# A change to a kernel

A Trainium2 kernel in Tile for eight cores. Each change is traced through the code before it is run; then its result is given, and at the end why.

## The inputs

From the reference program:

~~~python
kernel_name = 'mk_decoder_postln_d1_seqx_r4_7a6ce6'
~~~

The reference program's inputs, by name, type and shape, before any split over the cores:

~~~text
x: bfloat16 [4, 512, 256]
ctx_1024: bfloat16 [4, 512, 256]
L0_attn_Wq: bfloat16 [256, 256]
L0_attn_bq: bfloat16 [256]
L0_attn_Wk: bfloat16 [256, 256]
L0_attn_bk: bfloat16 [256]
L0_attn_Wv: bfloat16 [256, 256]
L0_attn_bv: bfloat16 [256]
L0_attn_Wo: bfloat16 [256, 256]
L0_attn_bo: bfloat16 [256]
L0_xattn_Wq: bfloat16 [256, 256]
L0_xattn_bq: bfloat16 [256]
L0_xattn_Wk: bfloat16 [256, 256]
L0_xattn_bk: bfloat16 [256]
L0_xattn_Wv: bfloat16 [256, 256]
L0_xattn_bv: bfloat16 [256]
L0_xattn_Wo: bfloat16 [256, 256]
L0_xattn_bo: bfloat16 [256]
L0_ffn_gate_w: bfloat16 [256, 8]
L0_ffn_gate_b: bfloat16 [8]
L0_ffn_w1: bfloat16 [8, 256, 1024]
L0_ffn_b1: bfloat16 [8, 1024]
L0_ffn_w2: bfloat16 [8, 1024, 256]
L0_ffn_b2: bfloat16 [8, 256]
L0_ffn_ws1: bfloat16 [256, 1024]
L0_ffn_bs1: bfloat16 [1024]
L0_ffn_ws2: bfloat16 [1024, 256]
L0_ffn_bs2: bfloat16 [256]
~~~

## The kernel

This version passes the check below.

~~~python
import ml_dtypes
import numpy as np
from contextlib import ExitStack
import concourse.bass as bass
from concourse import mybir
from concourse.masks import make_identity
from concourse.libnrt import PhysicalAddress, get_dma_mask_from_physical, logical_to_physical_core_id
F32 = mybir.dt.float32
BF = mybir.dt.bfloat16
U32 = mybir.dt.uint32
AF = mybir.ActivationFunctionType
ALU = mybir.AluOpType
AX = mybir.AxisListType
PE = mybir.EngineType.PE
ACT = mybir.EngineType.Activation
SP = mybir.EngineType.SP
DVE = mybir.EngineType.DVE
POOL = mybir.EngineType.Pool
NEG = -1e30
LIMIT = 8 * 128 + 7.0
def input_shard_spec():
    return {
        "x": (("core_a", "core_b"), None, None),
        "ctx_1024": (("core_a", "core_b"), None, None),
    }
def _const_bf():
    k = np.arange(128)[:, None]
    q = np.arange(128)[None, :]
    utri = (k <= q).astype(np.float32)
    ones = np.ones((128, 128), np.float32)
    iota = np.tile(np.arange(1, 129, dtype=np.float32)[None, :], (128, 1))
    iota8 = np.tile(np.arange(8, dtype=np.float32)[None, :], (128, 1))
    even = ((np.arange(128) // 16) % 2 == 0).astype(np.float32)[:, None]
    slot = np.arange(1, 129, dtype=np.float32)[:, None]
    return np.concatenate([utri, ones, iota, iota8, even, 1.0 - even, slot], axis=1).astype(ml_dtypes.bfloat16)
def _const_mask():
    m = np.zeros((2, 128, 4, 256), np.float32)
    p = np.arange(128)
    for h in range(2):
        for t in range(2):
            qpos = ((3 - t) if h else t) * 128 + p
            for kb in range(4):
                kpos = kb * 128 + p
                m[h, :, kb, t * 128:(t + 1) * 128] = np.where(kpos[:, None] > qpos[None, :], NEG, 0.0)
    return m.reshape(2, 128, 1024).astype(ml_dtypes.bfloat16)
def kernel(tc, ins, outs):
    nc = tc.nc
    out = outs[0]
    V, S, T, G, P = nc.vector, nc.scalar, nc.tensor, nc.gpsimd, nc.sync
    cb_d = nc.inline_tensor(_const_bf(), name="cbf")
    cm_d = nc.inline_tensor(_const_mask(), name="cmask")
    with ExitStack() as es:
        sb = es.enter_context(tc.sbuf_pool(name="sb", bufs=1))
        wk = es.enter_context(tc.sbuf_pool(name="wk", bufs=2))
        order = ExitStack()
        es.enter_context(order)
        order.enter_context(tc.manual_schedule(engines={PE, ACT, SP}))
        dve_order = ExitStack()
        es.enter_context(dve_order)
        pools = ExitStack()
        cur = {}
        def phase(name, n_big, n_sm):
            pools.close()
            cur["p"] = pools.enter_context(tc.psum_pool(name=name, bufs=1, reuse_waits="tile"))
            cur["n"] = (n_big, n_sm)
        def sm(name, dt=F32):
            return cur["p"].tile([128, 512 if dt is F32 else 1024], dt, name=name, tag="sm", bufs=cur["n"][1])
        def big(name):
            return cur["p"].tile([128, 2, 512], F32, name=name, tag="big", bufs=cur["n"][0])
        phase("psA", 0, 8)
        x = ins["x"]
        ctx = ins["ctx_1024"]
        def wview(key):
            return ins[key].rearrange("(c p) n -> p c n", p=128)
        def wtile(nm):
            return sb.tile([128, 2, 256], BF, name=nm)
        zz = sb.tile([128, 512], BF, name="zz")
        V.memset(zz[:], 0.0)
        orow = sb.tile([128, 520], BF, name="orow")
        V.memset(orow[:], 0.0)
        b2 = sb.tile([128, 256], BF, name="b2")
        V.memset(b2[:], 0.0)
        Cbz = sb.tile([128, 2, 128], BF, name="Cbz")
        V.memset(Cbz[:], 0.0)
        V.memset(Cbz[:, :, 16:17], 1.0)
        def warm(n, w=512, tile=None):
            pz = sm("pz") if tile is None else tile
            for _ in range(n):
                T.matmul(pz[:, 0:w], lhsT=zz[:, 0:128], rhs=zz[:, 0:w], start=True, stop=True, skip_group_check=True)
        for i in range(3):
            warm(2)
        warm(1, 256)
        xs = sb.tile([128, 4, 256], BF, name="xs")
        ident = sb.tile([128, 128], BF, name="ident")
        for h, eng in enumerate((P, S)):
            eng.dma_start(out=xs[:, 2 * h:2 * h + 2], in_=x[0, h * 256:(h + 1) * 256, :].rearrange("(t p) n -> p t n", p=128))
        wk1, wq1, wv1, wo1 = wtile("wk1"), wtile("wq1"), wtile("wv1"), wtile("wo1")
        S.dma_start(out=wq1[:], in_=wview("L0_attn_Wq"))
        S.dma_start(out=wk1[:], in_=wview("L0_attn_Wk"))
        S.preload_act_table_set("natural_log_exp_and_others")
        brow1 = [sb.tile([n, 128], BF, name=f"brow1_{n}") for n in (4, 2)]
        def brow_load(i):
            key = ("L0_attn_bk", "L0_attn_bq", "L0_attn_bv")[i]
            dst = brow1[1][:, :] if i == 2 else brow1[0][2 * i:2 * i + 2, :]
            P.dma_start(out=dst, in_=ins[key].rearrange("(a b) -> a b", b=128))
        brow_load(1)
        brow_load(0)
        h_t = T.partition_id() % 2
        h_g = G.partition_id() % 2
        mask = sb.tile([128, 4, 256], BF, name="mask")
        G.dma_start(out=mask[:], in_=cm_d[bass.ds(h_g, 1), :, :].rearrange("a p (k n) -> (a p) k n", k=4))
        make_identity(nc, ident[:])
        P.dma_start(out=wv1[:], in_=wview("L0_attn_Wv"))
        brow_load(2)
        P.dma_start(out=wo1[:], in_=wview("L0_attn_Wo"))
        cs = sb.tile([128, 4, 256], BF, name="cs")
        P.dma_start(out=cs[:], in_=ctx[0, :, :].rearrange("(t p) n -> p t n", p=128))
        cb = sb.tile([128, 395], BF, name="cb")
        utri = cb[:, 0:128]
        ones = cb[:, 128:256]
        iota = cb[:, 256:384]
        iota8 = cb[:, 384:392]
        xw = sb.tile([128, 4, 2, 256], BF, name="xw")
        for i, key in enumerate(("L0_xattn_Wk", "L0_xattn_Wv", "L0_xattn_Wq", "L0_xattn_Wo")):
            P.dma_start(out=xw[:, i], in_=wview(key))
            if i == 1:
                P.dma_start(out=cb[:], in_=cb_d[:, :])
        brow2 = sb.tile([76, 128], BF, name="brow2")
        r = 0
        brofs = {}
        for key, n in (("L0_xattn_bk", 2), ("L0_xattn_bq", 2), ("L0_ffn_bs1", 8)):
            G.dma_start(out=brow2[r:r + n, :], in_=ins[key].rearrange("(a b) -> a b", b=128))
            brofs[key] = r
            r += n
        G.dma_start(out=brow2[r:r + 64, :], in_=ins["L0_ffn_b1"].rearrange("e (a b) -> (e a) b", b=128))
        brofs["L0_ffn_b1"] = r
        nb2 = r + 64
        xo = sb.tile([128, 2, 256], BF, name="xo")
        for t in range(2):
            G.dma_start(out=xo[:, t, :], in_=x[0, bass.ds(h_g * ((3 - 2 * t) * 128) + t * 128, 128), :])
        bo_b = sb.tile([128, 256], BF, name="bo_b")
        G.dma_start(out=bo_b[:], in_=ins["L0_attn_bo"].rearrange("(a n) -> a n", a=1).to_broadcast([128, 256]))
        for i, key in enumerate(("L0_xattn_bv", "L0_xattn_bo", "L0_ffn_gate_b")):
            n = 8 if i == 2 else 256
            G.dma_start(out=orow[0:1, i * 256:i * 256 + n], in_=ins[key].rearrange("(a b) -> a b", a=1))
        G.dma_start(out=b2[16:17, :], in_=ins["L0_ffn_bs2"].rearrange("(a b) -> a b", a=1))
        gw = sb.tile([128, 2, 8], BF, name="gw")
        P.dma_start(out=gw[:], in_=wview("L0_ffn_gate_w"))
        P.dma_start(out=b2[0:8, :], in_=ins["L0_ffn_b2"][:, :])
        ws1 = sb.tile([128, 2, 1024], BF, name="ws1")
        ws2 = sb.tile([128, 8, 256], BF, name="ws2")
        w1a = sb.tile([128, 8, 2, 1024], BF, name="w1a")
        w2a = sb.tile([128, 8, 8, 256], BF, name="w2a")
        w1 = [w1a[:, e] for e in range(8)]
        w2 = [w2a[:, e] for e in range(8)]
        def moe_weight_loads(after):
            V.tensor_copy(out=ws1[0:1, 0, 0:1], in_=after)
            P.dma_start(out=ws1[:], in_=wview("L0_ffn_ws1"))
            P.dma_start(out=ws2[:], in_=ins["L0_ffn_ws2"].rearrange("(m p) n -> p m n", p=128))
            for e2 in range(3):
                expert_weight_loads(e2)
        def expert_weight_loads(e2):
            pair = slice(2 * e2, 2 * e2 + 2)
            P.dma_start(out=w1a[:, pair], in_=ins["L0_ffn_w1"][pair].rearrange("e (c p) n -> p e c n", p=128))
            P.dma_start(out=w2a[:, pair], in_=ins["L0_ffn_w2"][pair].rearrange("e (m p) n -> p e m n", p=128))
        eps = sb.tile([128, 1], F32, name="eps")
        V.memset(eps[:], 1e-5)
        recv = sb.tile([128, 2, 2, 4, 256], BF, name="recv")
        V.memset(recv[:], 0.0)
        VE = sb.tile([128, 4, 257], BF, name="VE")
        V.memset(VE[:, :, 256:257], 1.0)
        V2 = sb.tile([128, 3, 16, 17], BF, name="V2")
        V.memset(V2[:, :, :, 16:17], 1.0)
        eo = sb.tile([128, 3], F32, name="eo")
        xob = sb.tile([128, 2, 256], F32, name="xob")
        G.tensor_tensor(out=xob[:], in0=xo[:], in1=bo_b[:].unsqueeze(1).to_broadcast([128, 2, 256]), op=ALU.add)
        xT = sb.tile([128, 2, 512], BF, name="xT")
        for h in range(2):
            pts = [sm("pt_x", BF)] * 2 if h == 0 else [sm("pt_x", BF) for c in range(2)]
            for c in range(2):
                for t in range(2):
                    o = c * 256 + t * 128
                    T.transpose(pts[c][:, o:o + 128], xs[:, 2 * h + t, c * 128:(c + 1) * 128], ident[:])
            dst = xT[:, :, h * 256:(h + 1) * 256]
            if h == 0:
                V.tensor_copy(out=dst, in_=pts[0][:, 0:512].rearrange("p (c n) -> p c n", c=2))
            else:
                V.tensor_copy(out=dst[:, 0], in_=pts[0][:, 0:256])
                S.copy(out=dst[:, 1], in_=pts[1][:, 256:512])
        bcol1 = sb.tile([128, 6], F32, name="bcol1")
        def bias_columns(i):
            pt = sm("pt_b1", BF)
            n = 4 - 2 * i
            T.transpose(pt[:, 0:n], brow1[i][:, :], ident[0:n, 0:n])
            V.tensor_copy(out=bcol1[:, 4 * i:4 * i + n], in_=pt[:, 0:n])
        bias_columns(0)
        KT = sb.tile([128, 2, 512], BF, name="KT")
        QT = sb.tile([128, 2, 256], BF, name="QT")
        VT = sb.tile([128, 2, 512], BF, name="VT")
        def project_k(h):
            pks = [sm("pk") for m in range(2)]
            cols = slice(h * 256, (h + 1) * 256)
            for m in range(2):
                for c in range(2):
                    T.matmul(pks[m][:, 0:256], lhsT=wk1[:, c, m * 128:(m + 1) * 128], rhs=xT[:, c, cols],
                             start=c == 0, stop=c == 1)
            V.tensor_scalar(out=KT[:, 0, cols], in0=pks[0][:, 0:256], scalar1=bcol1[:, 0:1], scalar2=None, op0=ALU.add)
            S.activation(out=KT[:, 1, cols], in_=pks[1][:, 0:256], func=AF.Identity, bias=bcol1[:, 1:2])
        def project_v(m):
            pk = sm("pv")
            for c in range(2):
                T.matmul(pk[:], lhsT=wv1[:, c, m * 128:(m + 1) * 128], rhs=xT[:, c, :], start=c == 0, stop=c == 1)
            if m == 0:
                V.tensor_scalar(out=VT[:, 0, :], in0=pk[:], scalar1=bcol1[:, 4:5], scalar2=None, op0=ALU.add)
            else:
                S.activation(out=VT[:, 1, :], in_=pk[:], func=AF.Identity, bias=bcol1[:, 5:6])
        def blk(t):
            return h_t * ((3 - 2 * t) * 128) + t * 128
        for m in range(2):
            pq = sm("pq")
            for t in range(2):
                for c in range(2):
                    T.matmul(pq[:, t * 128:(t + 1) * 128], lhsT=wq1[:, c, m * 128:(m + 1) * 128],
                             rhs=xT[:, c, bass.ds(blk(t), 128)], start=c == 0, stop=c == 1)
            if m == 0:
                V.tensor_scalar(out=QT[:, 0, :], in0=pq[:, 0:256], scalar1=bcol1[:, 2:3], scalar2=None, op0=ALU.add)
            else:
                S.activation(out=QT[:, 1, :], in_=pq[:, 0:256], func=AF.Identity, bias=bcol1[:, 3:4])
        project_k(0)
        bias_columns(1)
        project_k(1)
        PT = sb.tile([128, 4, 256], BF, name="PT")
        for kb in range(4):
            if kb % 2 == 0:
                project_v(kb // 2)
                sc = sm("sc")
            o = sc[:, (kb % 2) * 256:(kb % 2) * 256 + 256]
            for m in range(2):
                T.matmul(o, lhsT=KT[:, m, kb * 128:(kb + 1) * 128], rhs=QT[:, m, :], start=m == 0, stop=False)
            T.matmul(o, lhsT=ident[:], rhs=mask[:, kb, :], start=False, stop=True)
            if kb % 2:
                S.activation(out=PT[:, kb - 1:kb + 1, :].rearrange("p k n -> p (k n)"), in_=sc[:], func=AF.Exp,
                             scale=1.0 / 16)
        cT = sb.tile([128, 2, 384], BF, name="cT")
        xwT = sb.tile([128, 4, 2, 256], BF, name="xwT")
        K2 = [sb.tile([128, 2, 384], BF, name=f"K2_{par}") for par in range(2)]
        bcol = sb.tile([128, nb2], F32, name="bcol")
        def bc(key, i):
            o = brofs[key] + i
            return bcol[:, o:o + 1]
        def xw_transpose(i, eng, later=False):
            pt = sm("pt_w", BF)
            for ec in range(2):
                for fc in range(2):
                    o = ec * 256 + fc * 128
                    T.transpose(pt[:, o:o + 128], xw[:, i, fc, ec * 128:(ec + 1) * 128], ident[:])
            def evac():
                (V.tensor_copy if eng is V else S.copy)(out=xwT[:, i].rearrange("p c n -> p (c n)"), in_=pt[:, 0:512])
            if later:
                return evac
            evac()
        for t in range(4):
            pv = sm("pv2")
            for m in range(2):
                T.matmul(pv[:, 0:256], lhsT=VT[:, m, t * 128:(t + 1) * 128], rhs=wo1[:, m, :], start=m == 0, stop=m == 1)
            (S.copy if t % 2 else V.tensor_copy)(out=VE[:, t, 0:256], in_=pv[:, 0:256])
        for c in range(2):
            pt = sm("pt_c", BF)
            for t in range(3):
                T.transpose(pt[:, t * 128:(t + 1) * 128],
                            cs[:].rearrange("p t n -> p (t n)")[:, bass.ds(2 * blk(t) + c * 128, 128)], ident[:])
            V.tensor_copy(out=cT[:, c, :], in_=pt[:, 0:384])
        def ln_moments(xin, pfx):
            st = wk.tile([128, 6], F32, name="st", tag=f"st{pfx}")
            V.bn_stats(out=st[:], in_=xin)
            mv = wk.tile([128, 2], F32, name="mv", tag=f"mv{pfx}")
            V.bn_aggr(out=mv[:], in_=st[:])
            return mv
        def ln_rstd(mv, pfx):
            ln = wk.tile([128, 1], F32, name="ln", tag=f"ln{pfx}")
            S.activation(out=ln[:], in_=mv[:, 1:2], func=AF.Ln, bias=eps[:])
            rs = wk.tile([128, 1], F32, name="rs", tag=f"rs{pfx}")
            S.activation(out=rs[:], in_=ln[:], func=AF.Exp, scale=-0.5)
            return rs
        def ln_stats(xin, pfx):
            mv = ln_moments(xin, pfx)
            return mv, ln_rstd(mv, pfx)
        def ln_apply(eng, o, xin, mv, rs):
            eng.tensor_scalar(out=o, in0=xin, scalar1=mv[:, 0:1], scalar2=rs[:], op0=ALU.subtract, op1=ALU.mult)
        x1f = sb.tile([128, 2, 256], F32, name="x1f")
        x1l = sb.tile([128, 2, 256], BF, name="x1l")
        x1b = sb.tile([128, 2, 256], BF, name="x1b")
        rsum = sb.tile([128, 66], F32, name="rsum")
        def self_pv(probs):
            po = sm("po")
            for k in range(4):
                T.matmul(po[:, 0:257], lhsT=probs(k), rhs=VE[:, k, :], start=k == 0, stop=k == 3)
            return po
        def self_norm(q, po, ri, eng):
            xp, mv = self_moments([po], [ri], [q])[0]
            self_apply(q, xp, mv, ln_rstd(mv, "a"), eng)
        def self_moments(po, ri, qs):
            n = range(len(po))
            xp = [wk.tile([128, 256], F32, name="xp") for i in n]
            st = [wk.tile([128, 6], F32, name="st", tag="sta") for i in n]
            mv = [wk.tile([128, 2], F32, name="mv", tag="mva") for i in n]
            def recip(i):
                V.reciprocal(out=ri[i], in_=po[i][:, 256:257])
            recip(0)
            for i, q in zip(n, qs):
                V.scalar_tensor_tensor(out=xp[i][:], in0=po[i][:, 0:256], scalar=ri[i], in1=xob[:, q, :], op0=ALU.mult,
                                       op1=ALU.add)
                if i:
                    V.bn_aggr(out=mv[i - 1][:], in_=st[i - 1][:])
                if i + 1 < len(po):
                    recip(i + 1)
                V.bn_stats(out=st[i][:], in_=xp[i][:])
            V.bn_aggr(out=mv[-1][:], in_=st[-1][:])
            return list(zip(xp, mv))
        def self_apply(q, xp, mv, rs, eng):
            ln_apply(V, x1b[:, q, :], xp[:], mv, rs)
            ln_apply(eng, x1f[:, q, :], xp[:], mv, rs)
            eng.tensor_tensor(out=x1l[:, q, :], in0=x1f[:, q, :], in1=x1b[:, q, :], op=ALU.subtract)
        def k2_proj(m):
            pk = sm("pk2")
            for c in range(2):
                T.matmul(pk[:, 0:384], lhsT=xwT[:, 0, c, m * 128:(m + 1) * 128], rhs=cT[:, c, :], start=c == 0, stop=c == 1)
            return pk
        def k2_evac(m, pk, pars=range(2)):
            for par in pars:
                S.activation(out=K2[par][:, m, :], in_=pk[:, 0:384], func=AF.Identity, scale=eo[:, par:par + 1],
                             bias=bkeo[:, 2 * par + m:2 * par + m + 1])
        dve_order.enter_context(tc.manual_schedule(engines={DVE}))
        pt = sm("pt_b", BF)
        T.transpose(pt[:, 0:nb2], brow2[:, :], ident[0:nb2, 0:nb2])
        V.tensor_copy(out=bcol[:], in_=pt[:, 0:nb2])
        V.tensor_copy(out=eo[:], in_=cb[:, 392:395])
        xw_transpose(0, S)
        assert brofs["L0_xattn_bk"] == 0
        pos = [self_pv(lambda k, q=q: PT[:, k, q * 128:(q + 1) * 128]) for q in range(2)]
        xw_transpose(1, S)
        xw_transpose(2, S)
        pk2 = [k2_proj(0), k2_proj(1)]
        xw3_evac = xw_transpose(3, V, later=True)
        xm = self_moments(pos, [rsum[:, 64 + q:65 + q] for q in range(2)], range(2))
        bkeo = sb.tile([128, 4], F32, name="bkeo")
        for par in range(2):
            V.tensor_scalar(out=bkeo[:, 2 * par:2 * par + 2], in0=bcol[:, 0:2], scalar1=eo[:, par:par + 1], scalar2=None,
                            op0=ALU.mult)
        moe_weight_loads(bcol[0:1, 0:1])
        xw3_evac()
        rs1 = [ln_rstd(mv, "a") for _, mv in xm]
        for q in range(2):
            self_apply(q, *xm[q], rs1[q], G)
        k2_evac(0, pk2[0])
        pv3 = [sm("pv3"), sm("pv3")]
        def v2_proj(t):
            o = pv3[t // 2][:, (t % 2) * 256:(t % 2) * 256 + 256]
            for c in range(2):
                T.matmul(o, lhsT=cT[:, c, t * 128:(t + 1) * 128], rhs=xwT[:, 1, c, :], start=c == 0, stop=False)
            T.matmul(o, lhsT=ones, rhs=orow[:, 0:256], start=False, stop=True)
        v2_proj(0)
        v2_proj(1)
        v2_proj(2)
        S.copy(out=V2[:, 0:2, :, 0:16], in_=pv3[0][:].rearrange("p (t h d) -> p t h d", d=16, t=2))
        k2_evac(1, pk2[1], [0])
        def transpose256(src, name, pool=sb, fill=None):
            dst = pool.tile([128, 2, 256], BF, name=name)
            for t in range(2):
                pt = sm("pt_" + name, BF)
                for c in range(2):
                    T.transpose(pt[:, c * 128:(c + 1) * 128], src[:, t, c * 128:(c + 1) * 128], ident[:])
                V.tensor_copy(out=dst[:, :, t * 128:(t + 1) * 128], in_=pt[:, 0:256].rearrange("p (c n) -> p c n", c=2))
                if fill is not None:
                    warm(1, 256, fill)
            return dst
        Q2 = [sb.tile([128, 256], BF, name=f"Q2_{m}") for m in range(2)]
        def project_q2(x1T):
            for m in range(2):
                pq = sm("pq2")
                for c in range(2):
                    T.matmul(pq[:, 0:256], lhsT=xwT[:, 2, c, m * 128:(m + 1) * 128], rhs=x1T[:, c, :], start=c == 0, stop=c == 1)
                if m == 0:
                    V.tensor_scalar(out=Q2[m][:], in0=pq[:, 0:256], scalar1=bc("L0_xattn_bq", m), scalar2=None, op0=ALU.add)
                else:
                    S.activation(out=Q2[m][:], in_=pq[:, 0:256], func=AF.Identity, bias=bc("L0_xattn_bq", m))
        x1T = transpose256(x1b, "x1T")
        V.tensor_copy(out=V2[:, 2, :, 0:16], in_=pv3[1][:, 0:256].rearrange("p (h d) -> p h d", d=16))
        project_q2(x1T)
        V.tensor_scalar(out=K2[1][:, 1, :], in0=pk2[1][:, 0:384], scalar1=bc("L0_xattn_bk", 1), scalar2=eo[:, 1:2],
                        op0=ALU.add, op1=ALU.mult)
        dve_order.close()
        phase("psB", 2, 2)
        units = []
        for c in range(2):
            units += [("own", c, par, gp) for par in range(2) for gp in range(2)]
            if c == 0:
                units += [("nbr", 0, 0, gp) for gp in range(2)]
        pps = {}
        AC = {}
        def scores(u):
            kind, c, par, gp = units[u]
            s2 = big("sc2")
            if kind == "own":
                for gi in range(2):
                    g = gp * 2 + gi
                    rows = slice(32 * g, 32 * g + 32)
                    for kb in range(2):
                        T.matmul(s2[:, gi, kb * 256:(kb + 1) * 256], lhsT=K2[par][rows, c, kb * 128:(kb + 1) * 128],
                                 rhs=Q2[c][rows, :], start=True, stop=True, tile_position=(32 * g, 0))
                pp = wk.tile([128, 2, 2, 256], BF, name="pp", tag="pp", bufs=4)
                S.activation(out=pp[:].rearrange("p a b n -> p a (b n)"), in_=s2[:], func=AF.Exp, scale=0.25)
            else:
                for gi in range(2):
                    g = gp * 2 + gi
                    rows = slice(32 * g, 32 * g + 32)
                    for c2 in range(2):
                        for pa in range(2):
                            o = (c2 * 2 + pa) * 128
                            T.matmul(s2[:, gi, o:o + 128], lhsT=K2[pa][rows, c2, 256:384], rhs=Q2[c2][rows, 128:256],
                                     start=True, stop=True, tile_position=(32 * g, 0))
                pp = wk.tile([128, 2, 2, 2, 128], BF, name="pn", tag="pn", bufs=2)
                S.activation(out=pp[:].rearrange("p g c a n -> p g (c a n)"), in_=s2[:], func=AF.Exp, scale=0.25)
            pps[u] = pp
        def pv_unit(u, c=None):
            kind, cu, par, gp = units[u]
            c = cu if c is None else c
            pp = pps[u]
            if (c, 0) not in AC:
                for q in range(2):
                    AC[c, q] = [sm("AC")[:, 0:272].rearrange("p (a h d) -> p a h d", a=2, h=8), True]
            def mm(q, a, hh, lhsT, kb, last):
                t = AC[c, q]
                T.matmul(t[0][:, a, hh, :], lhsT=lhsT, rhs=V2[:, kb, c * 8 + hh, :], start=t[1], stop=last, skip_group_check=True)
                t[1] = False
            if kind == "own":
                for q in range(2):
                    for gi in range(2):
                        hh = (gp * 2 + gi) * 2 + par
                        for kb in range(2):
                            w = pp[:, gi, kb, q * 128:(q + 1) * 128]
                            if kb == q:
                                mm(q, 0, hh, w, kb, True)
                            mm(q, 1, hh, w, kb, kb == 1 and q == 0)
            else:
                for gi in range(2):
                    for pa in range(2):
                        mm(1, 1, (gp * 2 + gi) * 2 + pa, pp[:, gi, c, pa, :], 2, True)
        tO = sb.tile([128, 2, 2, 2, 128], BF, name="tO")
        def sums(c, q):
            i = 16 * (2 * c + q)
            V.reciprocal(out=rsum[:, i:i + 16].rearrange("p (a h) -> p a h", a=2), in_=AC[c, q][0][:, :, :, 16])
        def combine(c, q):
            t = AC[c, q][0]
            i = 16 * (2 * c + q)
            rr = rsum[:, i:i + 16].rearrange("p (a h) -> p a h", a=2)
            V.tensor_tensor(out=tO[:, q, c].rearrange("p a (h d) -> p a h d", d=16), in0=t[:, :, :, 0:16],
                            in1=rr.unsqueeze(3).to_broadcast([128, 2, 8, 16]), op=ALU.mult)
        OT = sb.tile([128, 2, 2, 128], BF, name="OT")
        po2 = [cur["p"].tile([128, 512], F32, name="po2", tag=f"po2_{q}", bufs=1) for q in range(2)]
        def out_transpose(c, q, eng):
            o = po2[q][:, 256 + c * 128:256 + (c + 1) * 128]
            for a in range(2):
                T.matmul(o, lhsT=tO[:, q, c, a, :], rhs=ident[:], start=False, stop=a == 1, skip_group_check=True)
            (S.copy if eng is S else V.tensor_copy)(out=OT[:, q, c, :], in_=o)
        def out_mm(q, lhsT, rhs, start=False, stop=False):
            T.matmul(po2[q][:, 0:256], lhsT=lhsT, rhs=rhs, start=start, stop=stop, skip_group_check=True)
        def out_proj(c, q):
            out_mm(q, OT[:, q, c, :], xwT[:, 3, c, :], stop=c == 1)
        for u in range(2):
            scores(u)
        for q in range(2):
            out_mm(q, ident[:], x1b[:, q, :], start=True)
            out_mm(q, ones, orow[:, 256:512])
        extra = {}
        for q in range(2):
            out_mm(q, ident[:], x1l[:, q, :])
        extra[7] = lambda: [out_transpose(0, q, V) for q in range(2)]
        extra[9] = lambda: [out_proj(0, q) for q in range(2)]
        for u in range(len(units)):
            kind, c, par, gp = units[u]
            if u + 2 < len(units):
                scores(u + 2)
            pv_unit(u)
            if u in (6, 7):
                pv_unit(u - 2, 1)
            if u in extra:
                extra[u]()
            if u in (3, 5):
                sums(0, u // 4)
                combine(0, u // 4)
        x2b = sb.tile([128, 2, 256], BF, name="x2b")
        dve_order.enter_context(tc.manual_schedule(engines={DVE}))
        pz2 = big("pz2")[:, 0, :]
        warm(1, 512, pz2)
        for q in range(2):
            sums(1, q)
        for q in range(2):
            combine(1, q)
            out_transpose(1, q, S)
        for q in range(2):
            out_proj(1, q)
        warm(4, 512, pz2)
        sts = [ln_moments(po2[q][:, 0:256], "b") for q in range(2)]
        sts = [(mv, ln_rstd(mv, "b")) for mv in sts]
        for q in range(2):
            ln_apply(V, x2b[:, q, :], po2[q][:, 0:256], *sts[q])
        S.preload_act_table_set("gelu_and_others")
        def gate(x2T_, pool, eng, mid=None):
            pg = sm("pg")
            for t in range(2):
                o = pg[:, t * 8:(t + 1) * 8]
                for c in range(2):
                    T.matmul(o, lhsT=x2T_[:, c, t * 128:(t + 1) * 128], rhs=gw[:, c, :], start=c == 0, stop=False)
                T.matmul(o, lhsT=ones, rhs=orow[:, 512:520], start=False, stop=True)
            lg = pool.tile([128, 2, 8], F32, name="lg")
            V.tensor_copy(out=lg[:].rearrange("p t e -> p (t e)"), in_=pg[:, 0:16])
            mx = pool.tile([128, 2, 8], F32, name="mx")
            ix = pool.tile([128, 2, 8], U32, name="ix")
            for t in range(2):
                V.max(out=mx[:, t, :], in_=lg[:, t, :])
                V.max_index(out=ix[:, t, :], in_max=mx[:, t, :], in_values=lg[:, t, :])
            ixf = pool.tile([128, 2, 2], F32, name="ixf")
            V.tensor_copy(out=ixf[:], in_=ix[:, :, 0:2])
            oh = pool.tile([128, 2, 2, 8], F32, name="oh")
            for t in range(2):
                V.tensor_tensor(out=oh[:, t], in0=iota8.unsqueeze(1).to_broadcast([128, 2, 8]),
                                in1=ixf[:, t, :].unsqueeze(2).to_broadcast([128, 2, 8]), op=ALU.is_equal)
            Mb = pool.tile([128, 2, 8], BF, name="Mb")
            V.tensor_tensor(out=Mb[:], in0=oh[:, :, 0, :], in1=oh[:, :, 1, :], op=ALU.add)
            df = pool.tile([128, 2], F32, name="df")
            eng.tensor_tensor(out=df[:], in0=mx[:, :, 0], in1=mx[:, :, 1], op=ALU.subtract)
            if mid is not None:
                mid()
            th = pool.tile([128, 2], F32, name="th")
            S.activation(out=th[:], in_=df[:], func=AF.Tanh, scale=0.5)
            wt = pool.tile([128, 2, 2], F32, name="wt")
            eng.tensor_scalar(out=wt[:, :, 0], in0=th[:], scalar1=0.5, scalar2=0.5, op0=ALU.mult, op1=ALU.add)
            eng.tensor_scalar(out=wt[:, :, 1], in0=th[:], scalar1=-0.5, scalar2=0.5, op0=ALU.mult, op1=ALU.add)
            ohw = pool.tile([128, 2, 2, 8], F32, name="ohw")
            for t in range(2):
                eng.tensor_tensor(out=ohw[:, t], in0=oh[:, t], in1=wt[:, t, :].unsqueeze(2).to_broadcast([128, 2, 8]), op=ALU.mult)
            Cf = pool.tile([128, 2, 8], F32, name="Cf")
            eng.tensor_tensor(out=Cf[:], in0=ohw[:, :, 0, :], in1=ohw[:, :, 1, :], op=ALU.add)
            eng.tensor_copy(out=Cbz[:, :, 0:8], in_=Cf[:])
            return Mb, Cf
        hs = sb.tile([128, 8, 256], BF, name="hs")
        def shared1(half, bks=range(2)):
            for bk in bks:
                ph = sm("phs")
                for mi in range(2):
                    m = 4 * half + 2 * bk + mi
                    for c in range(2):
                        T.matmul(ph[:, mi * 256:(mi + 1) * 256], lhsT=ws1[:, c, m * 128:(m + 1) * 128], rhs=x2T[:, c, :],
                                 start=c == 0, stop=c == 1)
                for mi in range(2):
                    m = 4 * half + 2 * bk + mi
                    S.activation(out=hs[:, m, :], in_=ph[:, mi * 256:(mi + 1) * 256], func=AF.Gelu,
                                 bias=bc("L0_ffn_bs1", m))
        x2T = transpose256(x2b, "x2T", fill=pz2)
        def enter_moe():
            phase("psC", 0, 5)
            shared1(0)
        Mb, Cf = gate(x2T, sb, G, enter_moe)
        yac = [cur["p"].tile([128, 512], F32, name=f"yac{t}") for t in range(2)]
        ptb = cur["p"].tile([128, 512], F32, name="ptb")
        yacc = [yac[t][:, 0:256] for t in range(2)]
        dve_order.close()
        shared1(1, [0])
        pp_ = sm("ppos")
        T.matmul(pp_[:, 0:16], lhsT=utri, rhs=Mb[:].rearrange("p t e -> p (t e)"), start=True, stop=False)
        T.matmul(pp_[:, 8:16], lhsT=ones, rhs=Mb[:, 0, :], start=False, stop=True)
        rcl = sb.tile([128, 66], F32, name="rcl")
        G.tensor_scalar(out=rcl[:], in0=rsum[:], scalar1=1e-30, scalar2=1e20, op0=ALU.max, op1=ALU.min)
        rbad = sb.tile([128, 66], BF, name="rbad")
        V.tensor_tensor(out=rbad[:], in0=rcl[:], in1=rsum[:], op=ALU.not_equal)
        T.matmul(pp_[0:1, 32:98], lhsT=ones[:, 0:1], rhs=rbad[:], start=True, stop=True)
        for t in range(2):
            T.matmul(pp_[0:1, 128:136], lhsT=ones[:, 0:1], rhs=Mb[:, t, :], start=t == 0, stop=t == 1)
        shared1(1, [1])
        vpos = sb.tile([128, 16], F32, name="vpos")
        V.tensor_tensor(out=vpos[:], in0=pp_[:, 0:16], in1=Mb[:].rearrange("p t e -> p (t e)"), op=ALU.mult)
        V.tensor_copy(out=Cbz[:, :, 8:16], in_=vpos[:].rearrange("p (t e) -> p t e", t=2))
        Pe = sb.tile([128, 8, 2, 128], BF, name="Pe")
        def one_hot(e):
            for t in range(2):
                V.tensor_scalar(out=Pe[:, e, t, :], in0=iota, scalar1=vpos[:, t * 8 + e:t * 8 + e + 1], scalar2=None,
                                op0=ALU.is_equal)
        one_hot(0)
        flf = sb.tile([1, 16], F32, name="flf")
        V.memset(flf[:], 0.0)
        keys = sb.tile([1, 8], F32, name="keys")
        kmx = sb.tile([1, 8], F32, name="kmx")
        kix = sb.tile([1, 8], U32, name="kix")
        fl = sb.tile([1, 16], mybir.dt.int32, name="fl")
        def flags():
            V.scalar_tensor_tensor(out=keys[:], in0=pp_[0:1, 128:136], scalar=8.0, in1=iota8[0:1, :], op0=ALU.mult, op1=ALU.add)
            V.tensor_reduce(out=flf[:, 1:2], in_=pp_[0:1, 32:98], op=ALU.add, axis=AX.X)
            V.max(out=kmx[:], in_=keys[:])
            V.max_index(out=kix[:], in_max=kmx[:], in_values=keys[:])
            V.tensor_copy(out=flf[:, 2:5], in_=kmx[:, 0:3])
            V.tensor_copy(out=flf[:, 5:8], in_=kix[:, 0:3])
            V.tensor_scalar(out=flf[:, 0:1], in0=kmx[:, 1:2], scalar1=LIMIT, scalar2=0.0, op0=ALU.subtract, op1=ALU.max)
            V.tensor_tensor(out=flf[:, 0:1], in0=flf[:, 0:1], in1=flf[:, 1:2], op=ALU.add)
            V.tensor_copy(out=fl[:], in_=flf[:])
        def shared2(t, ms):
            for m in ms:
                T.matmul(yacc[t], lhsT=hs[:, m, t * 128:(t + 1) * 128], rhs=ws2[:, m, :], start=m == 0,
                         stop=False, skip_group_check=True)
        shared2(0, range(4))
        CT = sb.tile([128, 2, 128], BF, name="CT")
        every = sb.tile([128, 16, 256], BF, name="every")
        dram = es.enter_context(tc.tile_pool(name="dram", bufs=1, space=bass.MemoryType.DRAM))
        lists = dram.tile([16, 256], BF, name="lists")
        XT, hT, PTe, Y = {}, {}, {}, {}
        hot = {(e, t): Pe[:, e, t, :] for e in range(8) for t in range(2)}
        def dispatch(e, Pe=hot):
            pgx = sm("pgx")
            for c in range(2):
                for t in range(2):
                    T.matmul(pgx[:, c * 128:(c + 1) * 128], lhsT=x2b[:, t, c * 128:(c + 1) * 128], rhs=Pe[e, t],
                             start=t == 0, stop=t == 1)
            XT[e] = wk.tile([128, 2, 128], BF, name="XT", tag="XT", bufs=2)
            V.tensor_copy(out=XT[e][:].rearrange("p c n -> p (c n)"), in_=pgx[:, 0:256])
        def combine_weights(e):
            PTe[e] = wk.tile([128, 256], BF, name="PTe", tag="PTe", bufs=9)
            V.scalar_tensor_tensor(out=PTe[e][:], in0=every[:, 8 + e, :], scalar=eo[:, 2:3], in1=every[:, e, :],
                                   op0=ALU.is_equal, op1=ALU.mult)
        def combine_weights_x(pw):
            o = ptb[:, 0:256]
            for t in range(2):
                T.matmul(o[:, t * 128:(t + 1) * 128], lhsT=pw[t], rhs=ident[:], start=True, stop=True)
            PTe["x"] = wk.tile([128, 256], BF, name="PTe", tag="PTe", bufs=9)
            V.tensor_copy(out=PTe["x"][:], in_=o)
        def bias1(e, m):
            return bc("L0_ffn_b1", e * 8 + m)
        def first(e, bias1=bias1, w1=w1):
            hT[e] = wk.tile([128, 8, 128], BF, name="hT", tag="hT", bufs=2)
            for bk in range(2):
                phe = sm("phe")
                for mi in range(4):
                    m = 4 * bk + mi
                    for c in range(2):
                        T.matmul(phe[:, mi * 128:(mi + 1) * 128], lhsT=w1[e][:, c, m * 128:(m + 1) * 128], rhs=XT[e][:, c, :],
                                 start=c == 0, stop=c == 1)
                for mi in range(4):
                    m = 4 * bk + mi
                    S.activation(out=hT[e][:, m, :], in_=phe[:, mi * 128:(mi + 1) * 128], func=AF.Gelu,
                                 bias=bias1(e, m))
        def second(e, w2=w2):
            py = sm("py")
            for m in range(8):
                T.matmul(py[:, 0:256], lhsT=hT[e][:, m, :], rhs=w2[e][:, m, :], start=m == 0, stop=m == 7)
            if e != 7:
                Y[e] = wk.tile([128, 256], BF, name="Y", tag="Y", bufs=8)
            V.tensor_copy(out=Y[e][:], in_=py[:, 0:256])
        def scatter(*es, ts=range(2)):
            for t in ts:
                for e in es:
                    T.matmul(yacc[t], lhsT=PTe[e][:, t * 128:(t + 1) * 128], rhs=Y[e][:], start=False, stop=e in (7, "x"),
                             skip_group_check=True)
        def prepare(i, pool):
            ei = nc.values_load(fl[0:1, 5 + i:6 + i], engines=(PE, DVE), min_val=0, max_val=7)
            vx = pool.tile([128, 2], F32, name="vx")
            V.tensor_scalar(out=vx[:].unsqueeze(2), in0=vpos[:].rearrange("p (t e) -> p t e", t=2)[:, :, bass.ds(ei, 1)],
                            scalar1=128.0, scalar2=None, op0=ALU.subtract)
            cx = pool.tile([128, 2], F32, name="cx")
            V.tensor_copy(out=cx[:].unsqueeze(2), in_=Cf[:, :, bass.ds(ei, 1)])
            bx = pool.tile([128, 8], F32, name="bx")
            V.tensor_copy(out=bx[:], in_=bcol[:, bass.ds(ei * 8 + brofs["L0_ffn_b1"], 8)])
            px = pool.tile([128, 2, 2, 128], BF, name="px")
            for t in range(2):
                V.tensor_scalar(out=px[:, 0, t, :], in0=iota, scalar1=vx[:, t:t + 1], scalar2=None, op0=ALU.is_equal)
                V.tensor_scalar(out=px[:, 1, t, :], in0=iota, scalar1=vx[:, t:t + 1], scalar2=cx[:, t:t + 1],
                                op0=ALU.is_equal, op1=ALU.mult)
            return ei, bx, px
        def more_slots(item, between=lambda: None):
            ei, bx, px = item
            dispatch("x", {("x", t): px[:, 0, t, :] for t in range(2)})
            first("x", lambda e, m: bx[:, m:m + 1], {"x": w1a[:, bass.ds(ei, 1)].rearrange("p e c n -> p (e c) n")})
            combine_weights_x([px[:, 1, t, :] for t in range(2)])
            between()
            second("x", {"x": w2a[:, bass.ds(ei, 1)].rearrange("p e m n -> p (e m) n")})
            scatter("x")
        def rest(t):
            T.matmul(yacc[t], lhsT=ident[:], rhs=x2b[:, t, :], start=False, stop=False, skip_group_check=True)
            T.matmul(yacc[t], lhsT=CT[:, t, :], rhs=b2[:], start=False, stop=False, skip_group_check=True)
        dispatch(0)
        one_hot(1)
        shared2(0, range(4, 8))
        pc = sm("pcT", BF)
        for t in range(2):
            T.transpose(pc[:, t * 128:(t + 1) * 128], Cbz[:, t, :], ident[:])
        V.tensor_copy(out=CT[:].rearrange("p t n -> p (t n)"), in_=pc[:, 0:256])
        P.dma_start(out=lists[:, :], in_=CT[0:16].rearrange("p t n -> p (t n)"))
        P.dma_start(out=every[:], in_=lists[:, :].rearrange("(a e) n -> a e n", a=1).to_broadcast([128, 16, 256]))
        expert_weight_loads(3)
        for e in range(8):
            first(e)
            if e + 1 < 8:
                dispatch(e + 1)
            if e + 2 < 8:
                one_hot(e + 2)
            if e == 1:
                flags()
            combine_weights(e)
            if e == 0:
                rest(0)
            if e == 3:
                scatter(0, 1, ts=[0])
            if e >= 4:
                scatter(e - 2, ts=[0])
            if e >= 1:
                second(e - 1)
            if e == 3:
                flag = nc.values_load(fl[0:1, 0:1], engines=(PE, ACT, DVE))
                top = nc.values_load(fl[0:1, 2:3], engines=(PE, ACT, DVE))
            if e == 4:
                item = prepare(0, sb)
        Y[7] = sb.tile([128, 256], BF, name="Y7")
        def last():
            second(7)
            shared2(1, range(4))
            scatter(6, 7, ts=[0])
        with tc.If(top > int(LIMIT)) as over:
            more_slots(item, last)
        with over.Else():
            last()
        shared2(1, range(4, 8))
        rest(1)
        scatter(*range(8), ts=[1])
        S.preload_act_table_set("natural_log_exp_and_others")
        def safe_path():
            for q in range(2):
                s = sm("s_self")
                for m in range(2):
                    T.matmul(s[:], lhsT=QT[:, m, q * 128:(q + 1) * 128], rhs=KT[:, m, :], start=m == 0, stop=False)
                for kb in range(4):
                    T.matmul(s[:, kb * 128:(kb + 1) * 128], lhsT=mask[:, kb, q * 128:(q + 1) * 128], rhs=ident[:],
                             start=False, stop=kb == 3)
                mxs = slow.tile([128, 1], F32, name="mxs")
                V.tensor_reduce(out=mxs[:], in_=s[:], op=ALU.max, axis=AX.X)
                nms = slow.tile([128, 1], F32, name="nms")
                V.tensor_scalar(out=nms[:], in0=mxs[:], scalar1=-1.0 / 16, scalar2=None, op0=ALU.mult)
                p = slow.tile([128, 512], BF, name="p_self")
                S.activation(out=p[:], in_=s[:], func=AF.Exp, bias=nms[:], scale=1.0 / 16)
                pt = sm("pt_self", BF)
                for kb in range(4):
                    T.transpose(pt[:, kb * 128:(kb + 1) * 128], p[:, kb * 128:(kb + 1) * 128], ident[:])
                pT = slow.tile([128, 4, 128], BF, name="pT_self")
                V.tensor_copy(out=pT[:].rearrange("p k n -> p (k n)"), in_=pt[:, 0:512])
                ri = slow.tile([128, 1], F32, name="ri_self")
                self_norm(q, self_pv(lambda k: pT[:, k, :]), ri[:], V)
            project_q2(transpose256(x1b, "x1T_s", slow))
            Os = slow.tile([128, 2, 256], BF, name="Os")
            for q in range(2):
                nk = 2 + q
                for hd in range(16):
                    c, hh = divmod(hd, 8)
                    g, par = divmod(hh, 2)
                    rows = slice(32 * g, 32 * g + 32)
                    s = sm("s_x")
                    T.matmul(s[:, 0:nk * 128], lhsT=Q2[c][rows, q * 128:(q + 1) * 128], rhs=K2[par][rows, c, 0:nk * 128],
                             start=True, stop=True, tile_position=(32 * g, 0))
                    views = [s[:, q * 128:(q + 1) * 128], s[:, 0:nk * 128]]
                    mx2 = slow.tile([128, 2], F32, name="mx2")
                    nm2 = slow.tile([128, 2], F32, name="nm2")
                    l2 = slow.tile([128, 2], F32, name="l2")
                    pr = [slow.tile([128, 128], F32, name="p_own"), slow.tile([128, 384], F32, name="p_win")]
                    prv = [pr[0][:], pr[1][:, 0:nk * 128]]
                    for a in range(2):
                        V.tensor_reduce(out=mx2[:, a:a + 1], in_=views[a], op=ALU.max, axis=AX.X)
                    V.tensor_scalar(out=nm2[:], in0=mx2[:], scalar1=-0.25, scalar2=None, op0=ALU.mult)
                    for a in range(2):
                        S.activation(out=prv[a], in_=views[a], func=AF.Exp, bias=nm2[:, a:a + 1], scale=0.25)
                        V.tensor_reduce(out=l2[:, a:a + 1], in_=prv[a], op=ALU.add, axis=AX.X)
                    V.reciprocal(out=l2[:], in_=l2[:])
                    V.tensor_scalar(out=prv[1], in0=prv[1], scalar1=l2[:, 1:2], scalar2=None, op0=ALU.mult)
                    own = pr[1][:, q * 128:(q + 1) * 128]
                    V.scalar_tensor_tensor(out=own, in0=prv[0], scalar=l2[:, 0:1], in1=own, op0=ALU.mult, op1=ALU.add)
                    w = slow.tile([128, 384], BF, name="w_x")
                    V.tensor_copy(out=w[:, 0:nk * 128], in_=prv[1])
                    pt = sm("pt_x2", BF)
                    for kb in range(nk):
                        T.transpose(pt[:, kb * 128:(kb + 1) * 128], w[:, kb * 128:(kb + 1) * 128], ident[:])
                    wT = slow.tile([128, 384], BF, name="wT_x")
                    V.tensor_copy(out=wT[:, 0:nk * 128], in_=pt[:, 0:nk * 128])
                    po = sm("po_x")
                    for kb in range(nk):
                        T.matmul(po[:, 0:16], lhsT=wT[:, kb * 128:(kb + 1) * 128], rhs=V2[:, kb, hd, 0:16], start=kb == 0,
                                 stop=kb == nk - 1)
                    V.tensor_copy(out=Os[:, q, hd * 16:(hd + 1) * 16], in_=po[:, 0:16])
            OsT = transpose256(Os, "OsT", slow)
            acc = slow.tile([128, 2, 256], F32, name="acc")
            for q in range(2):
                po = sm("po_s")[:, 0:256]
                for c in range(2):
                    T.matmul(po, lhsT=OsT[:, c, q * 128:(q + 1) * 128], rhs=xwT[:, 3, c, :], start=c == 0, stop=False)
                for xr in (x1b, x1l):
                    T.matmul(po, lhsT=ident[:], rhs=xr[:, q, :], start=False, stop=False)
                T.matmul(po, lhsT=ones, rhs=orow[:, 256:512], start=False, stop=True)
                mv, rs = ln_stats(po, "b")
                ln_apply(V, x2b[:, q, :], po, mv, rs)
                ln_apply(V, acc[:, q, :], po, mv, rs)
            xT2 = transpose256(x2b, "x2T_s", slow)
            _, Cs = gate(xT2, slow, V)
            hsl = slow.tile([128, 8, 256], BF, name="hsl")
            CTs = slow.tile([128, 2, 128], BF, name="CTs")
            for t in range(2):
                pc = sm("pcT_s", BF)
                T.transpose(pc[:, 0:128], Cbz[:, t, :], ident[:])
                V.tensor_copy(out=CTs[:, t, :], in_=pc[:, 0:128])
            for e in range(9):
                wa, wb, bias = (ws1, ws2, ("L0_ffn_bs1", 0)) if e == 8 else (w1[e], w2[e], ("L0_ffn_b1", 8 * e))
                for m in range(8):
                    ph = sm("ph_s")
                    for c in range(2):
                        T.matmul(ph[:, 0:256], lhsT=wa[:, c, m * 128:(m + 1) * 128], rhs=xT2[:, c, :], start=c == 0,
                                 stop=c == 1)
                    S.activation(out=hsl[:, m, :], in_=ph[:, 0:256], func=AF.Gelu, bias=bc(bias[0], bias[1] + m))
                for t in range(2):
                    py = sm("py_s")[:, 0:256]
                    for m in range(8):
                        T.matmul(py, lhsT=hsl[:, m, t * 128:(t + 1) * 128], rhs=wb[:, m, :], start=m == 0,
                                 stop=m == 7 and e < 8)
                    if e == 8:
                        T.matmul(py, lhsT=CTs[:, t, :], rhs=b2[:], start=False, stop=True)
                        V.tensor_tensor(out=acc[:, t, :], in0=py, in1=acc[:, t, :], op=ALU.add)
                    else:
                        V.scalar_tensor_tensor(out=acc[:, t, :], in0=py, scalar=Cs[:, t, e:e + 1], in1=acc[:, t, :],
                                               op0=ALU.mult, op1=ALU.add)
            for t in range(2):
                V.tensor_copy(out=yacc[t], in_=acc[:, t, :])
        mine = [sb.tile([128, 256], BF, name=f"mine{t}") for t in range(2)]
        def final_norm():
            st = [wk.tile([128, 6], F32, name="st", tag="stc") for t in range(2)]
            mv = [wk.tile([128, 2], F32, name="mv", tag="mvc") for t in range(2)]
            ln = [wk.tile([128, 1], F32, name="ln", tag="lnc") for t in range(2)]
            rs = [wk.tile([128, 1], F32, name="rs", tag="rsc") for t in range(2)]
            for t in range(2):
                V.bn_stats(out=st[t][:], in_=yacc[t])
                V.bn_aggr(out=mv[t][:], in_=st[t][:])
                S.activation(out=ln[t][:], in_=mv[t][:, 1:2], func=AF.Ln, bias=eps[:])
                S.activation(out=rs[t][:], in_=ln[t][:], func=AF.Exp, scale=-0.5)
                ln_apply(V, mine[t][:], yacc[t], mv[t], rs[t])
        dve_order.enter_context(tc.manual_schedule(engines={DVE}))
        slow = es.enter_context(tc.sbuf_pool(name="slow", bufs=1))
        with tc.If(flag > 0, preferred_fallthrough_block=False) as rare:
            unsafe = nc.values_load(fl[0:1, 1:2], engines=(PE, ACT, DVE))
            with tc.If(unsafe > 0) as br:
                safe_path()
            with br.Else():
                for i in (1, 2):
                    key = nc.values_load(fl[0:1, 2 + i:3 + i], engines=(PE, ACT, DVE))
                    with tc.If(key > int(LIMIT)):
                        more_slots(prepare(i, slow))
            S.preload_act_table_set("natural_log_exp_and_others")
            final_norm()
        with rare.Else():
            final_norm()
        dve_order.close()
        order.close()
        with tc.collective(replica_groups=[list(range(8))], shared_outs=[recv[:]], sems=2) as cc:
            for arm in tc.SwitchCoreId([POOL]):
                rank = arm.logical % 8
                def phys(r):
                    return logical_to_physical_core_id(arm.logical - rank + r, arm.node_id_4, trn_type="TRN2")
                to = phys(0)
                pa = PhysicalAddress.from_phys(to, node_id=arm.node_id_4)
                for t in range(2):
                    cc.remote_dma(recv[:, t, rank % 2, rank // 2, :], mine[t][:], remote_sem=cc.sems[t], pid=pa.pnc,
                                  routing_id=pa.rid, dma_engine_mask=get_dma_mask_from_physical(arm.pa.phys, to))
                if rank == 0:
                    total = sum(get_dma_mask_from_physical(phys(r), to).bit_count() for r in range(8))
                    for t in range(2):
                        cc.wait_inc(cc.sems[t], total, acquire=[recv[:, t]])
        ov = out.rearrange("b (k p) n -> k p b n", p=128)
        for t in range(2):
            for h in range(2):
                k = t if h == 0 else 3 - t
                P.dma_start(out=ov[k], in_=recv[:, t, h])
        pools.close()
~~~

## The check

Each version is built for the chip and then run in the instruction-level simulator with its race detector on. The run must end, and the outputs must be finite and agree with the reference within bounds. A version can fail by a data race, a semaphore race, a deadlock, NaN or inf, wrong values, a read of memory that it has not written, or a refusal by the build. The simulator fills memory that was never written with NaN and refuses most reads of bytes that still belong to an earlier tile. Tile gives a tile its slot at its first write; tiles of one tag take their slots in the order in which the code first writes them, while other ready work may be reordered; a deadlock over slots is found when the kernel is built.

## Change 1, to the kernel above

~~~diff
--- before.py
+++ after.py
@@ -394,8 +394,7 @@
         units = []
         for c in range(2):
             units += [("own", c, par, gp) for par in range(2) for gp in range(2)]
-            if c == 0:
-                units += [("nbr", 0, 0, gp) for gp in range(2)]
+            units.append(("nbr", c, 0, 0))
         pps = {}
         AC = {}
         def scores(u):
@@ -411,20 +410,17 @@
                 pp = wk.tile([128, 2, 2, 256], BF, name="pp", tag="pp", bufs=4)
                 S.activation(out=pp[:].rearrange("p a b n -> p a (b n)"), in_=s2[:], func=AF.Exp, scale=0.25)
             else:
-                for gi in range(2):
-                    g = gp * 2 + gi
+                for g in range(4):
                     rows = slice(32 * g, 32 * g + 32)
-                    for c2 in range(2):
-                        for pa in range(2):
-                            o = (c2 * 2 + pa) * 128
-                            T.matmul(s2[:, gi, o:o + 128], lhsT=K2[pa][rows, c2, 256:384], rhs=Q2[c2][rows, 128:256],
-                                     start=True, stop=True, tile_position=(32 * g, 0))
-                pp = wk.tile([128, 2, 2, 2, 128], BF, name="pn", tag="pn", bufs=2)
-                S.activation(out=pp[:].rearrange("p g c a n -> p g (c a n)"), in_=s2[:], func=AF.Exp, scale=0.25)
+                    for pa in range(2):
+                        o = (g % 2 * 2 + pa) * 128
+                        T.matmul(s2[:, g // 2, o:o + 128], lhsT=K2[pa][rows, c, 256:384], rhs=Q2[c][rows, 128:256],
+                                 start=True, stop=True, tile_position=(32 * g, 0))
+                pp = wk.tile([128, 4, 2, 128], BF, name="pn", tag="pn", bufs=2)
+                S.activation(out=pp[:].rearrange("p (a g) b n -> p a (g b n)", a=2), in_=s2[:], func=AF.Exp, scale=0.25)
             pps[u] = pp
-        def pv_unit(u, c=None):
-            kind, cu, par, gp = units[u]
-            c = cu if c is None else c
+        def pv_unit(u):
+            kind, c, par, gp = units[u]
             pp = pps[u]
             if (c, 0) not in AC:
                 for q in range(2):
@@ -443,9 +439,9 @@
                                 mm(q, 0, hh, w, kb, True)
                             mm(q, 1, hh, w, kb, kb == 1 and q == 0)
             else:
-                for gi in range(2):
+                for g in range(4):
                     for pa in range(2):
-                        mm(1, 1, (gp * 2 + gi) * 2 + pa, pp[:, gi, c, pa, :], 2, True)
+                        mm(1, 1, 2 * g + pa, pp[:, g, pa, :], 2, True)
         tO = sb.tile([128, 2, 2, 2, 128], BF, name="tO")
         def sums(c, q):
             i = 16 * (2 * c + q)
@@ -475,30 +471,26 @@
         extra = {}
         for q in range(2):
             out_mm(q, ident[:], x1l[:, q, :])
-        extra[7] = lambda: [out_transpose(0, q, V) for q in range(2)]
-        extra[9] = lambda: [out_proj(0, q) for q in range(2)]
-        for u in range(len(units)):
-            kind, c, par, gp = units[u]
+        extra[3] = lambda: [f(0, 0) for f in (sums, combine)]
+        extra[4] = lambda: [f(0, 1) for f in (sums, combine)]
+        extra[6] = lambda: [out_transpose(0, q, V) for q in range(2)]
+        extra[8] = lambda: [out_proj(0, q) for q in range(2)]
+        for u in range(9):
             if u + 2 < len(units):
                 scores(u + 2)
             pv_unit(u)
-            if u in (6, 7):
-                pv_unit(u - 2, 1)
             if u in extra:
                 extra[u]()
-            if u in (3, 5):
-                sums(0, u // 4)
-                combine(0, u // 4)
         x2b = sb.tile([128, 2, 256], BF, name="x2b")
         dve_order.enter_context(tc.manual_schedule(engines={DVE}))
         pz2 = big("pz2")[:, 0, :]
-        warm(1, 512, pz2)
+        sums(1, 0)
+        combine(1, 0)
+        pv_unit(9)
+        sums(1, 1)
+        combine(1, 1)
         for q in range(2):
-            sums(1, q)
-        for q in range(2):
-            combine(1, q)
             out_transpose(1, q, S)
-        for q in range(2):
             out_proj(1, q)
         warm(4, 512, pz2)
         sts = [ln_moments(po2[q][:, 0:256], "b") for q in range(2)]
~~~

### Trace

1. Hunks in order.
 - Unit list: each half c now has four own units and one neighbour unit, so units 0-3 own c=0, 4 nbr c=0, 5-8 own c=1, 9 nbr c=1.
 - `scores`, neighbour branch: one unit covers four head groups g of one c. The PSUM index changes to `s2[:, g // 2, o:o + 128]`, and `pn` has shape [128, 4, 2, 128].
 - `pv_unit`: the override for c is gone; the neighbour loop runs over g in 0..3 and reads `pp[:, g, pa, :]`.
 - Loop: `extra` at 3, 4, 6, 8; `range(9)`; unit 9 is consumed after the loop.
 - Tail: the first `warm(1, 512, pz2)` goes, sums and combine are split around `pv_unit(9)`, and out_transpose and out_proj share one loop.

2. PSUM in psB. `phase("psB", 2, 2)` gives two `big` tiles of two banks each, two `sm` banks and one bank for each `po2`: 4 + 2 + 2 = 8. The change adds no tile. `big` is `[128, 2, 512]` F32, so index 1 selects a 2 KiB bank. In the neighbour branch `o = (g % 2 * 2 + pa) * 128` takes 0, 128, 256, 384, so the last write ends at 512. The bounds hold.

3. Neighbour layout. The writer puts (g, pa) at bank g//2, column (g%2*2+pa)*128. The Exp writes `pp[:].rearrange("p (a g) b n -> p a (g b n)", a=2)` from `s2[:]`. For g=3, pa=1: bank 1, column 384, which maps to a=1, inner g=1, b=1, hence `pp[:, 3, 1, :]`. The reader uses `2 * g + pa` as head with `pp[:, g, pa, :]`, and the earlier head was (gp*2+gi)*2+pa. They agree. Element counts match, 1024 per partition on both sides.

4. Are the operands written first? `K2[pa][rows, c, 256:384]` comes from `k2_evac(0, ...)`, `k2_evac(1, pk2[1], [0])` and the `V.tensor_scalar` into `K2[1][:, 1, :]`, all ahead of the loop. `V2[:, 2]` comes from the copy out of `pv3[1]` and the memset of its column 16. `Q2` comes from `project_q2`. Nothing unwritten is read.

5. Accumulators, tag `sm` with two slots. AC[0,0] and AC[0,1] are first written at u=0. At u=3 the own units of c=0 are complete, and q=0 gets no neighbour term, so `sums(0,0)` and `combine(0,0)` see complete sums. At u=4 `mm(1, 1, ...)` adds the neighbour to AC[0,1], after which `extra[4]` reads it. At u=5 AC[1,0] and AC[1,1] take the slots; both combines are already in the code and depend only on earlier PE work. No cycle of slots follows.
 The first `mm` of each AC carries `start=t[1]`, True once; later columns find cleared bits and overwrite. The neighbour arrives last into a=1 of q=1 and adds there.

6. `big` slots. Unit u uses slot u%2. `scores(9)` is issued at u=7 and waits for the Exp of unit 7. `pz2`, the eleventh big tile, is now first written in `warm(4, 512, pz2)`, waiting for the Exp of unit 8. Order of first writes is intact. Own `pp` has four buffers: unit 5 takes the slot of unit 0, read by `pv_unit(0)` before. The two `pn` tiles fit two buffers.

7. Tail. `sums(1,0)`/`combine(1,0)` read AC[1,0], complete after unit 8; `pv_unit(9)` writes only AC[1,1], a different bank. DVE's fixed order is 1,0 then 1,1, and PE's order places `pv_unit(9)` ahead of `out_transpose(1, 0, S)`, so no circular wait. In the merged loop `out_proj(1,0)` waits for the ACT copy to OT, then `out_transpose(1,1)` follows. `out_mm(..., start=True)` cleared each po2 bank early, and columns 384:512 are first written here. Values hold. `extra[6]` and `extra[8]` follow the combine at 3 and 4 and the copies at 6.

8. Back to the neighbour matmuls: which row tiles share a bank? Each contracts over `rows = slice(32 * g, 32 * g + 32)` with `tile_position=(32 * g, 0)`, and the output covers 128 partitions, so all four quadrants. Issue order at u=2, `scores(4)`:
 - g=0, pa=0: row tile 0, bank 0, columns 0:128
 - g=0, pa=1: row tile 0, bank 0, columns 128:256
 - g=1, pa=0: row tile 32, bank 0, columns 256:384
 - g=1, pa=1: row tile 32, bank 0, columns 384:512
 - g=2: row tile 64, bank 1, columns 0:256
 - g=3: row tile 96, bank 1, columns 256:512.
 Row tiles 0 and 32 write one bank, and 64 and 96 write the other.

9. Does anything hold the g=1 matmul until the g=0 matmul has drained? There is no reader in between: the Exp comes after all eight. They are all on PE, so they get queue order only. The Trainium skill, TensorE page, states that matmuls on distinct row groups run concurrently, starting about 4 ns apart. In-order completion does not prevent overlapping writes.
 The PSUM page says different row tiles may not access one bank at the same time, that software must keep them apart, and that such a pair in one bank × quadrant raises the collision error, with 1004 at four or more fp32 columns per matmul. Here each has 128 columns. Disjoint columns do not help, because a bank is one RAM per partition.
 Tile's tracking serialises two engines on a bank, but leaves two TensorE instructions to queue order, with row tiles as its stated exception.

10. Did the removed lines keep this apart? Before, `s2[:, gi, o:o + 128]` had g = gp*2+gi, so bank gi received one row tile only: row tile 32*g with all c2 and pa. The own branch still does that with `s2[:, gi, ...]`. Across units, the same bank is rewritten only after an Exp has read it, which orders the PE writes. So the shared bank is new to the neighbour unit, and recurs in `scores(9)`.

11. Weighing. Layout, accumulation, slots and order of the tail close. The fault left is the row-tile pair g=0/g=1 in bank 0 of unit 4's `s2`, met at the third trip's `scores(4)` on every schedule, since PE order is fixed. The build has no shape or operand to refuse there. The forecast is a PSUM bank conflict reported by the race detector; the remaining doubt is whether the check models concurrent row tiles.

Verdict before the run: it fails with a data race (chance of passing: 10 in 100).

### Result

The version failed with a data race.

~~~text
concourse.bass_interp.WorkerRaceCondition: Worker process crashed during simulation: 1 (exit code 1), 2 (exit code 1), 3 (exit code 1), 4 (exit code 1), 5 (exit code 1), 6 (exit code 1), 7 (exit code 1), 8 (exit code 1)
Worker 1 raised bass_rust.PsumBankConflict: PSUM bank conflict (core 0): PE WRITE(sc2_498) and the earlier PE WRITE(sc2_498) both use PSUM bank 2, partitions 0-31, and nothing orders them: the earlier instruction is PE instruction #314 and engine PE is only synchronized with PE instructions through #254. PSUM collision: two Tensor Engine matmuls from different row tiles (stationary operands at SBUF partitions 0 and 32, tiling mode 32x128) write the same PSUM bank quadrant (partitions 0-127 and 0-127) without ordering. The PE array runs different row tiles of one tiling mode concurrently; on tr [cut]
Prior Instruction I-500 :  PE Matmult out=[dt.float32@sc2_498_set+128:[[1024, 128], [1, 128]]] in=[dt.bfloat16@Q2_0_408_set+128:[[256, 32], [1, 128]], dt.bfloat16@K2_1_275_set+256:[[768, 32], [1, 128]]] start_tensor_calc=True stop_tensor_calc=True tile_size=(32, 128) tile_position=(0, 0) ldweights=False  layer=timed_kernel
Current Instruction I-501 :  PE Matmult out=[dt.float32@sc2_498_set+256:[[1024, 128], [1, 128]]] in=[dt.bfloat16@Q2_0_408_set+8320:[[256, 32], [1, 128]], dt.bfloat16@K2_0_274_set+24832:[[768, 32], [1, 128]]] start_tensor_calc=True stop_tensor_calc=True tile_size=(32, 128) tile_position=(32, 0) ldweights=False  layer=timed_kernel
Prior Instruction Traceback:
File "kernel.py", line 480, in kernel
scores(u + 2)
File "kernel.py", line 417, in scores
T.matmul(s2[:, g // 2, o:o + 128], lhsT=K2[pa][rows, c, 256:384], rhs=Q2[c][rows, 128:256],
~~~

## Trying a fix

Steps 8 and 9 found it: I-500 (stationary operand at partition 0) and I-501 (partition 32) write bank 2 of `sc2_498` at columns 128 and 256 unordered, from `s2[:, g // 2, o:o + 128]`; the message's tail is cut. A repair must give all four row tiles of each neighbour unit separate banks, hence two `big` tiles.

~~~diff
--- before.py
+++ after.py
@@ -411,12 +411,16 @@
                 S.activation(out=pp[:].rearrange("p a b n -> p a (b n)"), in_=s2[:], func=AF.Exp, scale=0.25)
             else:
+                pp = wk.tile([128, 4, 2, 128], BF, name="pn", tag="pn", bufs=2)
                 for g in range(4):
+                    if g == 2:
+                        s2 = big("sc2")
                     rows = slice(32 * g, 32 * g + 32)
                     for pa in range(2):
-                        o = (g % 2 * 2 + pa) * 128
-                        T.matmul(s2[:, g // 2, o:o + 128], lhsT=K2[pa][rows, c, 256:384], rhs=Q2[c][rows, 128:256],
+                        o = pa * 128
+                        T.matmul(s2[:, g % 2, o:o + 128], lhsT=K2[pa][rows, c, 256:384], rhs=Q2[c][rows, 128:256],
                                  start=True, stop=True, tile_position=(32 * g, 0))
-                pp = wk.tile([128, 4, 2, 128], BF, name="pn", tag="pn", bufs=2)
-                S.activation(out=pp[:].rearrange("p (a g) b n -> p a (g b n)", a=2), in_=s2[:], func=AF.Exp, scale=0.25)
+                    if g % 2:
+                        S.activation(out=pp[:, g - 1:g + 1].rearrange("p g b n -> p g (b n)"), in_=s2[:, :, 0:256],
+                                     func=AF.Exp, scale=0.25)
             pps[u] = pp
         def pv_unit(u):
~~~

Each bank of a neighbour tile now receives one row tile, and reuse of a slot waits for the Exp that read it. The risk is the slot order: two more `big` tiles are taken, and each waits only for an earlier Exp, already ahead in ACT order, so no cycle should arise. Both Exp halves fill `pp` in the layout that `pv_unit` reads. PSUM space stays at eight banks. A hidden second fault in the reordered tail remains possible but looks unlikely. Chance of passing: 90 in 100.

The patched version passed the check.

The run confirms that the patch cures the fault, with the change's reordered loop and tail intact; the patched version was not run on a chip. It gives up the packing: a neighbour unit takes two half-used `big` tiles and two Exps. "A repair must give all four row tiles of each neighbour unit separate banks" is too strong: only 0 with 32 and 64 with 96 shared a bank, and an ordering between the two would also do.

## Why change 1 failed

The deciding rule is in the Trainium skill's PSUM page: different row tiles may not write one PSUM bank at once, and software must order them. The unit of conflict is bank × quadrant, so disjoint columns do not help. Before the change `s2[:, gi, o:o + 128]` with `g = gp * 2 + gi` gave each bank one row tile.

A chip would be harmed too (not run): the page measured status 1004 at four or more fp32 columns per matmul, and here there are 128.

The trace in hindsight. The forecast was right. Steps 8 and 9 decided it: they listed the matmuls of `scores(4)`, found two row tiles in one bank, and asked what orders them. Step 10 correctly named what protected the earlier code. The result settles the doubt left in step 11, since the check does model concurrent row tiles. The failing run stopped at the conflict, so it did not test the accumulators and the tail of steps 5 and 7; the patched version keeps both and passed. Its `big` tiles number thirteen with `pz2`, where step 6 counts eleven for the change alone.

To carry over. When matmuls with different `tile_position` rows are repacked into a PSUM tile, list the bank each row tile writes; two row tiles of one tiling mode in one bank × quadrant need an ordering between them, and queue order on PE or disjoint columns do not supply it.
